# Finer three-way column split of the last pair's product, gating, tanh and store in the gated recurrence kernel

A Trainium2 kernel in raw Bass, reviewed for correctness before it was run.

## The reference

~~~python
import numpy as np
import jax
import jax.numpy as jnp
def _softmax(x, axis=-1):
    return jax.nn.softmax(x, axis=axis)
def _gelu(x):
    return jax.nn.gelu(x, approximate=True)
def _silu(x):
    return jax.nn.silu(x)
def _sigmoid(x):
    return jax.nn.sigmoid(x)
def _layernorm(x, axis=-1, eps=1e-05):
    m = jnp.mean(x, axis=axis, keepdims=True)
    v = jnp.var(x, axis=axis, keepdims=True)
    return (x - m) / jnp.sqrt(v + eps)
def _scatter_add(tgt, idx, src, axis=0):
    return tgt.at[idx].add(src)
def _segment_sum(src, seg, n):
    return jax.ops.segment_sum(src, seg, n)
kernel_name = 'mk_rec_standalone_d1_rec_r8_596371'
def setup_inputs(seed: int=0):
    np.random.seed(seed)
    _w = jnp.asarray
    def _rec_inputs():
        import jax
        import jax.numpy as jnp
        _rk = jax.random.key(seed)
        r_state = -0.000928989 + 1.00043 * jax.random.normal(jax.random.fold_in(_rk, 1), (2048, 256), jnp.float32)
        r_token = jax.random.randint(jax.random.fold_in(_rk, 2), (2048,), 49, 31986, jnp.int32)
        return (r_state, r_token)
    r_state, r_token = _rec_inputs()
    def _L0_rec_setup():
        import jax, jax.numpy as jnp
        import numpy as np
        VOCAB = 4000
        HIDDEN = 256
        NLAYERS = 6
        BATCH = 512
        key = jax.random.key(seed)
        k1, k2, k3, k4 = jax.random.split(key, 4)
        state = jax.random.normal(k1, (BATCH, HIDDEN), dtype=jnp.float32)
        token = jax.random.randint(k2, (BATCH,), 0, VOCAB, dtype=jnp.int32)
        ih = jax.random.normal(k3, (NLAYERS, VOCAB, HIDDEN), dtype=jnp.float32) * 0.02
        hh = jax.random.normal(k4, (NLAYERS, HIDDEN, HIDDEN), dtype=jnp.float32) * 0.02
        return {'state': state, 'token': token, 'ih': ih, 'hh': hh}
    _L0_rec_all = _L0_rec_setup()
    _L0_rec_in = {k: v for k, v in _L0_rec_all.items() if k in ('ih', 'hh')}
    del _L0_rec_all
    return {'r_state': r_state, 'r_token': r_token, 'L0_rec_ih': _L0_rec_in['ih'], 'L0_rec_hh': _L0_rec_in['hh']}
def reference(r_state, r_token, L0_rec_ih, L0_rec_hh):
    import jax
    import jax.numpy as jnp
    def _L0_rec_ref(state, token, ih, hh):
        import jax, jax.numpy as jnp
        import numpy as np
        VOCAB = 4000
        HIDDEN = 256
        NLAYERS = 6
        BATCH = 512
        n_layers = ih.shape[0]
        for i in range(n_layers):
            gate = ih[i][token]
            state = jnp.tanh(state + jnp.matmul(state, hh[i]) * gate)
        return state
    y = _L0_rec_ref(r_state, r_token, L0_rec_ih, L0_rec_hh)
    return y
_drawn_inputs = setup_inputs
def setup_inputs(seed=0):
    import zlib
    import numpy as np
    out = dict(_drawn_inputs(seed))
    spreads = {}
    factors = {'L0_rec_ih': 3.854, 'L0_rec_hh': 3.835}
    for name, (base, spread) in spreads.items():
        noise = np.random.default_rng([zlib.crc32(name.encode()), seed]).standard_normal(out[name].shape)
        drawn = base * np.exp(spread * noise) if base else spread * noise
        out[name] = jnp.asarray(drawn.astype(out[name].dtype))
    for name, factor in factors.items():
        out[name] = (out[name] * factor).astype(out[name].dtype)
    return out
~~~

## The kernel before

This version passed the check below.

~~~python
import concourse.bass as bass
from concourse import mybir
from contextlib import ExitStack
def gated_recurrence(nc, token, state_cols, state_rows, weights, gate_first, gate_later, gate_rows, out):
    fp32, fp16 = mybir.dt.float32, mybir.dt.float16
    i32, u32 = mybir.dt.int32, mybir.dt.uint32
    ALU = mybir.AluOpType
    ACT = mybir.ActivationFunctionType
    P = 128
    ROWS = token.shape[0]
    LAYERS, _, KC, HID = weights.shape
    VOCAB = gate_rows.shape[0]
    TILES = ROWS // P
    PAIR = 2
    PAIRS = TILES // PAIR
    LAST = LAYERS - 1
    SPLIT = LAYERS - 1
    order = [(l, q) for l in range(LAYERS) for q in range(PAIRS)]
    at = {lq: i for i, lq in enumerate(order)}
    STEPS = len(order)
    END = STEPS - 1
    DMA_PAIRS = (1, 3, 5, 7)
    PE_INSTEAD = ((4, 7),)
    TURN_LAG = 3
    HEAD_LAG, HEAD_ROWS_LAG = 3, 1
    REST_LAG, REST_ROWS_LAG = 5, 3
    LAST_ON_DVE = (2, 6, 7)
    MORE_ON_DVE = ()
    FIRST = (0, 1, 2, 3)
    GATHERS = (4, 5, 6, 7, 8, 9, 10, 11, 12, 13, 14, 15, 0, 1, 2, 3)
    ACT_FILLS = {-1: (5, 8, 10, 12, 13, 14, 15), 1: (0,), 2: (1,)}
    DVE_FILLS = {-1: (4, 6, 7), 0: (9,), 1: (11,), 3: (2, 3)}
    GROUPS = ((0, 1), (1, SPLIT))
    SUMS_AT = {0: 0, 2: 1, 3: 2, 4: 3, 6: 4}
    TOTALS_AT = {4: 0, 8: 1}
    SCALES_AT = {2: 0, 8: 1}
    HEADS_AT = {3: 0, 9: 1, 17: 2, 25: 3, 33: 4}
    RESTS_AT = {5: 0, 11: 1, 19: 2, 27: 3, 35: 4}
    WARM = 3
    TOP = 14
    STATE_SCALE = float(2 ** 15)
    MANTISSA, BIAS = 23, 127
    INDEX_STEPS, SCALE_STEPS = 3, 4
    LOAD_LAG = 8
    AHEAD = 2
    WEIGHTS_WITH = {0: (0, 1), 1: (2,), 2: (3,), 3: (4,), 7: (5,)}
    ROW_BANKS = 3
    PRODUCTS, TURNED, COPIES = 3, 2, 2
    def by_dma(i):
        return order[i][0] < LAST and order[i][1] in DMA_PAIRS and order[i] not in PE_INSTEAD
    def by_pe(i):
        return order[i][0] < LAST and not by_dma(i)
    def on_pool(i):
        layer, q = order[i]
        return layer > 0 and not (layer == LAST and q in LAST_ON_DVE) and order[i] not in MORE_ON_DVE
    def pe_turns(i):
        return sum(by_pe(n) for n in range(i + 1))
    def dma_turns(i):
        return sum(by_dma(n) for n in range(i + 1))
    def pool_adds(i):
        return sum(on_pool(n) for n in range(i + 1))
    def vector_adds(i):
        return i + 1 - pool_adds(i)
    def landed(l, q):
        return 16 * sum(by_dma(at[n, q]) for n in range(l + 1))
    def cuts(i):
        return [slice(j, j + 1) for j in range(PAIR)] if i == END else [slice(0, PAIR)]
    with ExitStack() as ctx:
        def sb(name, shape, dt):
            return ctx.enter_context(nc.sbuf_tensor(name, shape, dt))
        def ps(name, shape, dt):
            return ctx.enter_context(nc.psum_tensor(name, shape, dt))
        def sem(name):
            return ctx.enter_context(nc.semaphore(name))
        state = sb("state", [P, TILES, HID], fp32)
        first_cols = sb("first_cols", [P, PAIRS, KC, PAIR * P], fp32)
        split_cols = sb("split_cols", [P, PAIRS, 2, PAIR, KC, P], fp16)
        split_rows = sb("split_rows", [P, PAIRS, 2, PAIR, HID], fp16)
        gates = sb("gates", [P, TILES, LAYERS, HID], fp32)
        last_rows = sb("last_rows", [P, LAYERS * HID], fp32)
        sums = sb("sums", [P, PAIRS, PAIR, HID], fp32)
        last_row = sums[0:1, PAIRS - ROW_BANKS:].rearrange("p q j h -> p (q j h)")
        w_full = sb("w_full", [P, LAYERS, KC * HID], fp32)
        w_head = sb("w_head", [P, SPLIT, KC * HID], fp16)
        w_rest = sb("w_rest", [P, SPLIT, KC * HID], fp16)
        w_abs = sb("w_abs", [P, KC * HID], fp32)
        w_sum = sb("w_sum", [P, SPLIT], fp32)
        w_total = sb("w_total", [P, SPLIT], fp32)
        w_expo = sb("w_expo", [P, SPLIT], i32)
        w_up = sb("w_up", [P, SPLIT], i32)
        w_down = sb("w_down", [P, SPLIT], i32)
        ones = sb("ones", [P, P], fp32)
        ident = sb("ident", [P, P], fp32)
        tok = sb("tok", [P, TILES], i32)
        wrap = sb("wrap", [P, TILES], fp32)
        tok_wrapped = sb("tok_wrapped", [P, TILES], fp32)
        index = sb("index", [P, TILES], u32)
        limit = sb("limit", [P, 1], i32)
        limit_f = sb("limit_f", [P, 1], fp32)
        products = [ps(f"products{n}", [P, PAIR, HID], fp32) for n in range(PRODUCTS)]
        turned = [ps(f"turned{n}", [P, PAIR, KC, P], fp32) for n in range(TURNED)]
        copies = [ps(f"copies{n}", [P, PAIR, HID], fp32) for n in range(COPIES)]
        spare = ps("spare", [P, PAIR, HID], fp32)
        row_banks = [turned[0][:, :, :, :].rearrange("p j k r -> p (j k r)"),
                     turned[1][:, :, :, :].rearrange("p j k r -> p (j k r)"),
                     copies[0][:, :, :].rearrange("p j h -> p (j h)")]
        tok_in = sem("tok_in")
        last_in = sem("last_in")
        w_in = [sem(f"w_in{l}") for l in range(LAYERS)]
        cols_in = [sem(f"cols_in{q}") for q in range(PAIRS)]
        rows_in = [sem(f"rows_in{q}") for q in range(PAIRS)]
        first_in = [sem(f"first_in{q}") for q in range(PAIRS)]
        gates_in = [sem(f"gates_in{q}") for q in range(PAIRS)]
        row_repeated = sem("row_repeated")
        last_rows_ready = sem("last_rows_ready")
        act_filled = sem("act_filled")
        vector_filled = sem("vector_filled")
        ident_zero = sem("ident_zero")
        ident_ready = sem("ident_ready")
        limit_ready = sem("limit_ready")
        ones_ready = sem("ones_ready")
        index_steps = sem("index_steps")
        scale_steps = sem("scale_steps")
        w_sum_ready = sem("w_sum_ready")
        total_ready = sem("total_ready")
        w_head_ready = sem("w_head_ready")
        w_rest_ready = sem("w_rest_ready")
        product_ready = sem("product_ready")
        gated_ready = sem("gated_ready")
        vector_added = sem("vector_added")
        pool_added = sem("pool_added")
        state_ready = sem("state_ready")
        turned_ready = sem("turned_ready")
        turned_in = [sem(f"turned_in{q}") for q in range(PAIRS)]
        copy_ready = sem("copy_ready")
        head_ready = sem("head_ready")
        rest_ready = sem("rest_ready")
        head_rows_ready = sem("head_rows_ready")
        rest_rows_ready = sem("rest_rows_ready")
        stored = sem("stored")
        def pair_rows(t, q):
            return t[:, PAIR * q:PAIR * (q + 1), :]
        def product_bank(i, cut):
            return spare if cut.stop - cut.start < PAIR and cut.start > 0 else products[i % PRODUCTS]
        def turned_bank(i):
            return turned[(pe_turns(i) - 1) % TURNED]
        def copy_bank(i):
            return copies[(dma_turns(i) - 1) % COPIES]
        block = ctx.enter_context(nc.Block())
        @block.sync
        def _(sp):
            def load_cols(q):
                sp.dma_start(first_cols[:, q].rearrange("p c r -> p (c r)"),
                             state_cols[q].rearrange("k c r -> k (c r)")).then_inc(cols_in[q], 16)
            def load_rows(q):
                sp.dma_start(pair_rows(state, q), pair_rows(state_rows, q)).then_inc(rows_in[q], 16)
            def load_weights(l):
                sp.dma_start(w_full[:, l], weights[l].rearrange("p c n -> p (c n)")).then_inc(w_in[l], 16)
            def load_pair(q):
                if q >= AHEAD:
                    sp.wait_ge(rows_in[q - AHEAD], 16)
                load_cols(q)
                if q == 0:
                    load_weights(0)
                load_rows(q)
                for l in WEIGHTS_WITH.get(q, ()):
                    if l > 0:
                        load_weights(l)
            sp.dma_start(tok[:, :], token.rearrange("(p t) -> p t", t=TILES)).then_inc(tok_in, 16)
            sp.dma_start(last_row[:, :], gate_rows[VOCAB - 1:VOCAB]).then_inc(last_in, 16)
            for i in range(STEPS):
                if i < PAIRS:
                    load_pair(i)
                if i >= LOAD_LAG and by_dma(i - LOAD_LAG):
                    q = order[i - LOAD_LAG][1]
                    sp.wait_ge(rest_rows_ready, dma_turns(i - LOAD_LAG))
                    sp.dma_start_transpose(split_cols[:, q].rearrange("p s j k r -> p (s j k) r"),
                                           split_rows[:, q].rearrange("p s j n -> p (s j n)")).then_inc(turned_in[q], 16)
            out_v = out.rearrange("(p t) h -> p t h", t=TILES)
            stores = 0
            for i in range(STEPS):
                layer, q = order[i]
                if layer == LAST:
                    for n, cut in enumerate(cuts(i)):
                        stores += 1
                        sp.wait_ge(state_ready, i + 1 + n)
                        sp.dma_start(pair_rows(out_v, q)[:, cut], pair_rows(state, q)[:, cut]).then_inc(stored, 16)
            sp.wait_ge(stored, 16 * stores)
        @block.gpsimd
        def _(pool):
            nc.gpsimd.iota(limit[:, :], pattern=[[0, 1]], base=VOCAB - 1, channel_multiplier=1).then_inc(limit_ready, 1)
            nc.gpsimd.memset(ident[:, :], 0.0).then_inc(ident_zero, 1)
            pool.wait_ge(ident_zero, 1)
            nc.gpsimd.affine_select(out=ident[:, :], in_=ident[:, :], compare_op=ALU.not_equal, fill=1.0,
                                    base=0, pattern=[[-1, P]], channel_multiplier=1).then_inc(ident_ready, 1)
            pool.wait_ge(index_steps, INDEX_STEPS)
            by_act = [t for tiles in ACT_FILLS.values() for t in tiles]
            by_vector = [t for tiles in DVE_FILLS.values() for t in tiles]
            def offset(t):
                return bass.IndirectOffsetOnAxis(ap=index[:, t:t + 1], axis=0)
            for t in FIRST:
                pool.indirect_dma_start(gates[:, t, 0, :], None, gate_first, offset(t)).then_inc(first_in[t // PAIR], 16)
            for t in GATHERS:
                if t in by_act:
                    pool.wait_ge(act_filled, by_act.index(t) + 1)
                else:
                    pool.wait_ge(vector_filled, by_vector.index(t) + 1)
                if t in FIRST:
                    pool.indirect_dma_start(gates[:, t, 1:, :].rearrange("p l h -> p (l h)"), None, gate_later, offset(t),
                                            bounds_check=VOCAB - 1, oob_is_err=False).then_inc(gates_in[t // PAIR], 16)
                else:
                    pool.indirect_dma_start(gates[:, t].rearrange("p l h -> p (l h)"), None, gate_rows, offset(t),
                                            bounds_check=VOCAB - 1, oob_is_err=False).then_inc(gates_in[t // PAIR], 16)
            for i in range(STEPS):
                if on_pool(i):
                    q = order[i][1]
                    pool.wait_ge(gated_ready, i + 1)
                    nc.gpsimd.tensor_tensor(sums[:, q], sums[:, q], pair_rows(state, q),
                                            ALU.add).then_inc(pool_added, 1)
        @block.tensor
        def _(pe):
            def first_product(q, j, bank):
                for k in range(KC):
                    last = nc.tensor.matmul(bank[:, j, :], first_cols[:, q, k, j * P:(j + 1) * P],
                                            w_full[:, 0, k * HID:(k + 1) * HID],
                                            start=(k == 0), stop=(k == KC - 1))
                return last
            def split_product(l, q, j, bank):
                terms = [(s, w, k) for k in range(KC) for s, w in ((0, w_head), (0, w_rest), (1, w_head))]
                for n, (s, w, k) in enumerate(terms):
                    last = nc.tensor.matmul(bank[:, j, :], split_cols[:, q, s, j, k, :],
                                            w[:, l - 1, k * HID:(k + 1) * HID],
                                            start=(n == 0), stop=(n == len(terms) - 1))
                return last
            def product(i):
                layer, q = order[i]
                if layer == 0:
                    pe.wait_ge(cols_in[q], 16)
                    if i == 0:
                        pe.wait_ge(w_in[0], 16)
                elif by_dma(at[layer - 1, q]):
                    pe.wait_ge(turned_in[q], landed(layer - 1, q))
                else:
                    pe.wait_ge(rest_ready, pe_turns(at[layer - 1, q]))
                if layer > 0 and i == min(at[layer, p] for p in range(PAIRS)):
                    pe.wait_ge(w_rest_ready, layer)
                if i >= PRODUCTS:
                    pe.wait_ge(gated_ready, i + 1 - PRODUCTS)
                for cut in cuts(i):
                    bank = product_bank(i, cut)
                    for j in range(cut.start, cut.stop):
                        last = first_product(q, j, bank) if layer == 0 else split_product(layer, q, j, bank)
                    last.then_inc(product_ready, 1)
            def turn(i):
                q = order[i][1]
                pe.wait_ge(state_ready, i + 1)
                if pe_turns(i) > TURNED:
                    pe.wait_ge(rest_ready, pe_turns(i) - TURNED)
                for j in range(PAIR):
                    for k in range(KC):
                        last = nc.tensor.transpose(turned_bank(i)[:, j, k, :],
                                                   state[:, PAIR * q + j, k * P:(k + 1) * P], ident[:, :])
                last.then_inc(turned_ready, 1)
            def totals(group):
                lo, hi = GROUPS[group]
                pe.wait_ge(w_sum_ready, hi)
                nc.tensor.matmul(spare[:, 0, lo:hi], ones[:, :], w_sum[:, lo:hi],
                                 start=True, stop=True).then_inc(total_ready, 1)
            pe.wait_ge(ones_ready, 1)
            for _ in range(WARM):
                nc.tensor.matmul(spare[:, 0, 0:P], ones[:, :], ones[:, :], start=True, stop=True)
            pe.wait_ge(last_in, 16)
            for n in range(ROW_BANKS):
                nc.tensor.matmul(row_banks[n], ones[0:1, :], last_row[:, n * PAIR * HID:(n + 1) * PAIR * HID],
                                 start=True, stop=True).then_inc(row_repeated, 1)
            pe.wait_ge(ident_ready, 1)
            for i in range(STEPS):
                product(i)
                if i in TOTALS_AT:
                    totals(TOTALS_AT[i])
                if i >= TURN_LAG and by_pe(i - TURN_LAG):
                    turn(i - TURN_LAG)
        @block.scalar
        def _(act):
            def fill(t):
                act.wait_ge(last_rows_ready, ROW_BANKS)
                lo = 1 if t in FIRST else 0
                nc.scalar.activation(gates[:, t, lo:, :].rearrange("p l h -> p (l h)"), last_rows[:, lo * HID:],
                                     ACT.Copy).then_inc(act_filled, 1)
            def w_sums(l):
                act.wait_ge(w_in[1 + l], 16)
                if l >= 1:
                    act.wait_ge(w_sum_ready, l)
                nc.scalar.activation(w_abs[:, :], w_full[:, 1 + l, :], ACT.Abs,
                                     accum_out=w_sum[:, l:l + 1]).then_inc(w_sum_ready, 1)
            def w_make_head(l):
                act.wait_ge(scale_steps, (1 if l == 0 else 2) * SCALE_STEPS)
                nc.scalar.activation(w_head[:, l, :], w_full[:, 1 + l, :], ACT.Copy,
                                     scale=w_up[:, :].bitcast(fp32)[:, l:l + 1]).then_inc(w_head_ready, 1)
            def make_head(i):
                q = order[i][1]
                act.wait_ge(turned_ready, pe_turns(i))
                nc.scalar.activation(split_cols[:, q, 0], turned_bank(i)[:, :, :, :], ACT.Copy,
                                     scale=STATE_SCALE).then_inc(head_ready, 1)
            def make_head_rows(i):
                q = order[i][1]
                act.wait_ge(copy_ready, dma_turns(i))
                nc.scalar.activation(split_rows[:, q, 0], copy_bank(i)[:, :, :], ACT.Copy,
                                     scale=STATE_SCALE).then_inc(head_rows_ready, 1)
            def new_state(i):
                q = order[i][1]
                if on_pool(i):
                    act.wait_ge(pool_added, pool_adds(i))
                else:
                    act.wait_ge(vector_added, vector_adds(i))
                for n, cut in enumerate(cuts(i)):
                    if n >= 1:
                        act.wait_ge(vector_added, vector_adds(i) + n)
                    nc.scalar.activation(pair_rows(state, q)[:, cut], sums[:, q, cut], ACT.Tanh).then_inc(state_ready, 1)
                if by_dma(i):
                    if dma_turns(i) > COPIES:
                        act.wait_ge(rest_rows_ready, dma_turns(i) - COPIES)
                    nc.scalar.activation(copy_bank(i)[:, :, :], sums[:, q], ACT.Tanh).then_inc(copy_ready, 1)
            for t in ACT_FILLS[-1]:
                fill(t)
            for i in range(STEPS):
                if i >= HEAD_LAG and by_pe(i - HEAD_LAG):
                    make_head(i - HEAD_LAG)
                if i >= HEAD_ROWS_LAG and by_dma(i - HEAD_ROWS_LAG):
                    make_head_rows(i - HEAD_ROWS_LAG)
                new_state(i)
                for t in ACT_FILLS.get(i, ()):
                    fill(t)
                if i in SUMS_AT:
                    w_sums(SUMS_AT[i])
                if i in HEADS_AT:
                    w_make_head(HEADS_AT[i])
        @block.vector
        def _(dve):
            def fill(t):
                dve.wait_ge(last_rows_ready, ROW_BANKS)
                lo = 1 if t in FIRST else 0
                nc.vector.tensor_copy(gates[:, t, lo:, :].rearrange("p l h -> p (l h)"),
                                      last_rows[:, lo * HID:]).then_inc(vector_filled, 1)
            def scales(group):
                lo, hi = GROUPS[group]
                done = group * SCALE_STEPS
                dve.wait_ge(total_ready, group + 1)
                nc.vector.tensor_scalar(w_total[:, lo:hi], spare[:, 0, lo:hi], 2.0 ** -90, None,
                                        ALU.max).then_inc(scale_steps, 1)
                dve.wait_ge(scale_steps, done + 1)
                nc.vector.tensor_scalar(w_expo[:, lo:hi], w_total[:, lo:hi].bitcast(i32), 0x7F800000, None,
                                        ALU.bitwise_and).then_inc(scale_steps, 1)
                dve.wait_ge(scale_steps, done + 2)
                nc.vector.tensor_scalar(w_up[:, lo:hi], w_expo[:, lo:hi], -1.0,
                                        float((2 * BIAS + TOP) << MANTISSA),
                                        ALU.mult, ALU.add).then_inc(scale_steps, 1)
                nc.vector.tensor_scalar(w_down[:, lo:hi], w_expo[:, lo:hi], -float((TOP + 15) << MANTISSA), None,
                                        ALU.add).then_inc(scale_steps, 1)
            def w_make_rest(l):
                dve.wait_ge(w_head_ready, l + 1)
                nc.vector.scalar_tensor_tensor(out=w_rest[:, l, :], in0=w_full[:, 1 + l, :],
                                               scalar=w_up[:, :].bitcast(fp32)[:, l:l + 1], in1=w_head[:, l, :],
                                               op0=ALU.mult, op1=ALU.subtract).then_inc(w_rest_ready, 1)
            def gated(i, n, cut):
                layer, q = order[i]
                dve.wait_ge(product_ready, i + 1 + n)
                if layer == 0:
                    dve.wait_ge(first_in[q] if PAIR * q in FIRST else gates_in[q], 16 * PAIR)
                elif layer == 1 and PAIR * q in FIRST:
                    dve.wait_ge(gates_in[q], 16 * PAIR)
                product = product_bank(i, cut)[:, cut]
                g = pair_rows(gates, q)[:, cut, layer, :]
                if layer == 0:
                    nc.vector.tensor_tensor(sums[:, q, cut], product, g, ALU.mult).then_inc(gated_ready, 1)
                else:
                    down = w_down[:, :].bitcast(fp32)[:, layer - 1:layer]
                    nc.vector.scalar_tensor_tensor(out=sums[:, q, cut], in0=product, scalar=down, in1=g,
                                                   op0=ALU.mult, op1=ALU.mult).then_inc(gated_ready, 1)
            def add_state(i, n, cut):
                layer, q = order[i]
                dve.wait_ge(gated_ready, i + 1 + n)
                if layer == 0:
                    dve.wait_ge(rows_in[q], 16)
                nc.vector.tensor_tensor(sums[:, q, cut], sums[:, q, cut], pair_rows(state, q)[:, cut],
                                        ALU.add).then_inc(vector_added, 1)
            def make_rest(i):
                q = order[i][1]
                dve.wait_ge(head_ready, pe_turns(i))
                nc.vector.scalar_tensor_tensor(out=split_cols[:, q, 1], in0=turned_bank(i)[:, :, :, :],
                                               scalar=STATE_SCALE, in1=split_cols[:, q, 0], op0=ALU.mult,
                                               op1=ALU.subtract).then_inc(rest_ready, 1)
            def make_rest_rows(i):
                q = order[i][1]
                dve.wait_ge(head_rows_ready, dma_turns(i))
                nc.vector.scalar_tensor_tensor(out=split_rows[:, q, 1], in0=copy_bank(i)[:, :, :], scalar=STATE_SCALE,
                                               in1=split_rows[:, q, 0], op0=ALU.mult,
                                               op1=ALU.subtract).then_inc(rest_rows_ready, 1)
            nc.vector.memset(ones[:, :], 1.0).then_inc(ones_ready, 1)
            dve.wait_ge(limit_ready, 1)
            nc.vector.tensor_copy(limit_f[:, :], limit[:, :]).then_inc(limit_ready, 1)
            dve.wait_ge(tok_in, 16)
            nc.vector.tensor_scalar(wrap[:, :], tok[:, :], 0.0, float(VOCAB), ALU.is_lt,
                                    ALU.mult).then_inc(index_steps, 1)
            dve.wait_ge(index_steps, 1)
            nc.vector.tensor_tensor(tok_wrapped[:, :], tok[:, :], wrap[:, :], ALU.add).then_inc(index_steps, 1)
            dve.wait_ge(index_steps, 2)
            dve.wait_ge(limit_ready, 2)
            nc.vector.tensor_scalar(index[:, :], tok_wrapped[:, :], 0.0, limit_f[:, 0:1], ALU.max,
                                    ALU.min).then_inc(index_steps, 1)
            for n in range(ROW_BANKS):
                dve.wait_ge(row_repeated, n + 1)
                nc.vector.tensor_copy(last_rows[:, n * PAIR * HID:(n + 1) * PAIR * HID],
                                      row_banks[n]).then_inc(last_rows_ready, 1)
            for t in DVE_FILLS[-1]:
                fill(t)
            for i in range(STEPS):
                for n, cut in enumerate(cuts(i)):
                    gated(i, n, cut)
                    if n == 0 and i >= REST_LAG and by_pe(i - REST_LAG):
                        make_rest(i - REST_LAG)
                    if n == 0 and i >= REST_ROWS_LAG and by_dma(i - REST_ROWS_LAG):
                        make_rest_rows(i - REST_ROWS_LAG)
                    if not on_pool(i):
                        add_state(i, n, cut)
                for t in DVE_FILLS.get(i, ()):
                    fill(t)
                if i in SCALES_AT:
                    scales(SCALES_AT[i])
                if i in RESTS_AT:
                    w_make_rest(RESTS_AT[i])
def kernel(**inputs):
    import numpy as _np
    import concourse.bacc as _bacc
    from concourse import mybir as _mybir
    from concourse.bass_utils import run_bass_kernel_spmd as _run
    state = _np.asarray(inputs["r_state"])
    token = _np.asarray(inputs["r_token"])
    ih = _np.asarray(inputs["L0_rec_ih"])
    hh = _np.asarray(inputs["L0_rec_hh"])
    rows, hid = state.shape
    layers, vocab, _ = ih.shape
    tiles, chunks = rows // 128, hid // 128
    gate_rows = ih.transpose(1, 0, 2).reshape(vocab, layers * hid)
    gate_first = _np.concatenate([gate_rows[:, :hid], _np.repeat(gate_rows[-1:, :hid], 127, axis=0)])
    host = {
        "token": token,
        "state_cols": state.reshape(128, tiles // 2, 2, chunks, 128).transpose(1, 4, 3, 2, 0).reshape(
            tiles // 2, 128, chunks, 256),
        "state_rows": state.reshape(128, tiles, hid),
        "weights": hh.reshape(layers, chunks, 128, hid).transpose(0, 2, 1, 3),
        "gate_first": gate_first,
        "gate_later": gate_rows[:, hid:],
        "gate_rows": gate_rows,
    }
    nc = _bacc.Bacc("TRN2", target_bir_lowering=False, num_devices=1)
    arrays, args = {}, []
    for name, a in host.items():
        a = _np.ascontiguousarray(a)
        arrays[f"in_{name}"] = a
        args.append(nc.dram_tensor(f"in_{name}", a.shape, _mybir.dt.from_np(a.dtype), kind="ExternalInput").ap())
    args.append(nc.dram_tensor("out_0", (rows, hid), _mybir.dt.float32, kind="ExternalOutput").ap())
    gated_recurrence(nc, *args)
    r = _run(nc, [arrays], core_ids=[0])
    return r.results[0]["out_0"]
~~~

## The change

The last step's chain of product, gate, add, tanh and store cannot hide behind later work, so the change divides it more finely. The first tile of the last pair still goes as a whole. The second tile now goes as two 128-column halves, so that vector, scalar and store work on one half can begin while the other is still being produced. Each cut now carries a tile slice and a column slice through the sync, tensor, scalar and vector engines, and every earlier step keeps one full-width cut.

~~~diff
--- before.py
+++ after.py
@@ -62,10 +62,13 @@
     def vector_adds(i):
         return i + 1 - pool_adds(i)
     def landed(l, q):
         return 16 * sum(by_dma(at[n, q]) for n in range(l + 1))
+    ALL, LEFT, RIGHT = slice(0, HID), slice(0, HID // 2), slice(HID // 2, HID)
     def cuts(i):
-        return [slice(j, j + 1) for j in range(PAIR)] if i == END else [slice(0, PAIR)]
+        if i < END:
+            return [(slice(0, PAIR), ALL)]
+        return [(slice(0, 1), ALL), (slice(1, 2), LEFT), (slice(1, 2), RIGHT)]
     with ExitStack() as ctx:
         def sb(name, shape, dt):
             return ctx.enter_context(nc.sbuf_tensor(name, shape, dt))
         def ps(name, shape, dt):
@@ -140,9 +143,9 @@
         stored = sem("stored")
         def pair_rows(t, q):
             return t[:, PAIR * q:PAIR * (q + 1), :]
         def product_bank(i, cut):
-            return spare if cut.stop - cut.start < PAIR and cut.start > 0 else products[i % PRODUCTS]
+            return spare if cut[0].start > 0 else products[i % PRODUCTS]
         def turned_bank(i):
             return turned[(pe_turns(i) - 1) % TURNED]
         def copy_bank(i):
             return copies[(dma_turns(i) - 1) % COPIES]
@@ -183,9 +186,10 @@
                 if layer == LAST:
                     for n, cut in enumerate(cuts(i)):
                         stores += 1
                         sp.wait_ge(state_ready, i + 1 + n)
-                        sp.dma_start(pair_rows(out_v, q)[:, cut], pair_rows(state, q)[:, cut]).then_inc(stored, 16)
+                        sp.dma_start(pair_rows(out_v, q)[:, cut[0], cut[1]],
+                                     pair_rows(state, q)[:, cut[0], cut[1]]).then_inc(stored, 16)
             sp.wait_ge(stored, 16 * stores)
         @block.gpsimd
         def _(pool):
             nc.gpsimd.iota(limit[:, :], pattern=[[0, 1]], base=VOCAB - 1, channel_multiplier=1).then_inc(limit_ready, 1)
@@ -224,13 +228,13 @@
                     last = nc.tensor.matmul(bank[:, j, :], first_cols[:, q, k, j * P:(j + 1) * P],
                                             w_full[:, 0, k * HID:(k + 1) * HID],
                                             start=(k == 0), stop=(k == KC - 1))
                 return last
-            def split_product(l, q, j, bank):
+            def split_product(l, q, j, bank, cols):
                 terms = [(s, w, k) for k in range(KC) for s, w in ((0, w_head), (0, w_rest), (1, w_head))]
                 for n, (s, w, k) in enumerate(terms):
-                    last = nc.tensor.matmul(bank[:, j, :], split_cols[:, q, s, j, k, :],
-                                            w[:, l - 1, k * HID:(k + 1) * HID],
+                    last = nc.tensor.matmul(bank[:, j, cols], split_cols[:, q, s, j, k, :],
+                                            w[:, l - 1, k * HID + cols.start:k * HID + cols.stop],
                                             start=(n == 0), stop=(n == len(terms) - 1))
                 return last
             def product(i):
                 layer, q = order[i]
@@ -247,10 +251,11 @@
                 if i >= PRODUCTS:
                     pe.wait_ge(gated_ready, i + 1 - PRODUCTS)
                 for cut in cuts(i):
                     bank = product_bank(i, cut)
-                    for j in range(cut.start, cut.stop):
-                        last = first_product(q, j, bank) if layer == 0 else split_product(layer, q, j, bank)
+                    tiles, cols = cut
+                    for j in range(tiles.start, tiles.stop):
+                        last = first_product(q, j, bank) if layer == 0 else split_product(layer, q, j, bank, cols)
                     last.then_inc(product_ready, 1)
             def turn(i):
                 q = order[i][1]
                 pe.wait_ge(state_ready, i + 1)
@@ -315,9 +320,10 @@
                     act.wait_ge(vector_added, vector_adds(i))
                 for n, cut in enumerate(cuts(i)):
                     if n >= 1:
                         act.wait_ge(vector_added, vector_adds(i) + n)
-                    nc.scalar.activation(pair_rows(state, q)[:, cut], sums[:, q, cut], ACT.Tanh).then_inc(state_ready, 1)
+                    nc.scalar.activation(pair_rows(state, q)[:, cut[0], cut[1]], sums[:, q, cut[0], cut[1]],
+                                         ACT.Tanh).then_inc(state_ready, 1)
                 if by_dma(i):
                     if dma_turns(i) > COPIES:
                         act.wait_ge(rest_rows_ready, dma_turns(i) - COPIES)
                     nc.scalar.activation(copy_bank(i)[:, :, :], sums[:, q], ACT.Tanh).then_inc(copy_ready, 1)
@@ -368,22 +374,25 @@
                 if layer == 0:
                     dve.wait_ge(first_in[q] if PAIR * q in FIRST else gates_in[q], 16 * PAIR)
                 elif layer == 1 and PAIR * q in FIRST:
                     dve.wait_ge(gates_in[q], 16 * PAIR)
-                product = product_bank(i, cut)[:, cut]
-                g = pair_rows(gates, q)[:, cut, layer, :]
+                tiles, cols = cut
+                product = product_bank(i, cut)[:, tiles, cols]
+                g = pair_rows(gates, q)[:, tiles, layer, cols]
                 if layer == 0:
-                    nc.vector.tensor_tensor(sums[:, q, cut], product, g, ALU.mult).then_inc(gated_ready, 1)
+                    nc.vector.tensor_tensor(sums[:, q, tiles, cols], product, g, ALU.mult).then_inc(gated_ready, 1)
                 else:
                     down = w_down[:, :].bitcast(fp32)[:, layer - 1:layer]
-                    nc.vector.scalar_tensor_tensor(out=sums[:, q, cut], in0=product, scalar=down, in1=g,
+                    nc.vector.scalar_tensor_tensor(out=sums[:, q, tiles, cols], in0=product, scalar=down, in1=g,
                                                    op0=ALU.mult, op1=ALU.mult).then_inc(gated_ready, 1)
             def add_state(i, n, cut):
                 layer, q = order[i]
                 dve.wait_ge(gated_ready, i + 1 + n)
                 if layer == 0:
                     dve.wait_ge(rows_in[q], 16)
-                nc.vector.tensor_tensor(sums[:, q, cut], sums[:, q, cut], pair_rows(state, q)[:, cut],
+                tiles, cols = cut
+                nc.vector.tensor_tensor(sums[:, q, tiles, cols], sums[:, q, tiles, cols],
+                                        pair_rows(state, q)[:, tiles, cols],
                                         ALU.add).then_inc(vector_added, 1)
             def make_rest(i):
                 q = order[i][1]
                 dve.wait_ge(head_ready, pe_turns(i))
~~~

## The check

The check is the build for the chip, then a run in the instruction-level simulator with its race detector on. The run must end, and the outputs must be finite and agree with the reference within bounds. The ways it can end:

A. it passes
B. a data race: two accesses to the same memory (SBUF, PSUM or DRAM) that nothing orders, a PSUM bank conflict among them
C. a semaphore race: a wait that different increments can meet, or an increment or clear that is not ordered with a wait and can change what the wait sees
D. deadlock or hang: instructions wait on each other for ever, whether the build finds the cycle, the simulator stops, or the run times out
E. NaN or inf turns up in an output or on the way
F. wrong values: finite, but they differ from the reference by more than the check allows
G. a read of memory that was never written or still holds another tile's data, or an access out of bounds
H. the build refuses the kernel: no space, an operand or instruction that the hardware rules do not allow, or a check of the builder such as low-precision accumulation
I. the chip stops the program with an error

## The review, before the run

**PSUM at the last step (highest risk).** END is 47, layer 5, pair 7. The cuts are tile 0 ALL, tile 1 LEFT and tile 1 RIGHT.

`product_bank` returns `spare if cut[0].start > 0 else products[i % PRODUCTS]`. Tile 0 goes to `products[2]`, while LEFT and RIGHT both go to `spare`. `spare` is [128, 2, 256] fp32, which is 2 KiB per partition, so it is one bank. LEFT occupies `spare[:, 1, 0:128]` and RIGHT occupies `spare[:, 1, 128:256]`, on all four quadrants.

TensorE runs six LEFT matmuls, raises `product_ready` to 49, and goes straight on to six RIGHT matmuls. There is no wait inside `for cut in cuts(i)`. VectorE's `gated(47, 1, LEFT)` waits for `product_ready` of `i + 1 + n` = 49 and then reads `spare`. RIGHT's completion is only signalled by 50. Nothing orders the RIGHT writes against the LEFT read.

The bytes are disjoint but the bank is shared. The Trainium skill's page "PSUM — Partial Sum Buffer" says a TensorE write and a VectorE read of one bank and quadrant collide even at disjoint columns.

The old version had two cuts in two banks, so the PE never wrote a bank that VectorE could be reading.

Could other waits close this? `pe.wait_ge(gated_ready, i + 1 - PRODUCTS)` asks for 45, before any END gating. The `rest_ready` wait concerns step 39's operand. TensorE may in practice run far enough ahead to finish RIGHT before VectorE has gated and added tile 0. That is timing, not an order, and a happens-before detector at bank level would report it.

**PSUM values.** RIGHT's `start=(n == 0)` clears written bits over the whole bank but leaves the data. LEFT's accumulation has already ended, so its numbers survive. A collision aside, the sums are right.

**Earlier use of `spare`.** The last `totals` runs on the PE at step 8, and `scales(1)` reads it on VectorE at step 8. TensorE's wait for `gated_ready` 45 comes long after that read. Safe.

**`products[2]`.** Its last user is step 44, and `gated_ready` 45 covers that read. Safe.

**Semaphore counts.**
- `product_ready`: 47 + 3 = 50; waits at 48, 49, 50.
- `gated_ready`: the same three increments; `add_state` waits `i + 1 + n`. Pool's last wait is for an earlier step, so it is unaffected.
- `vector_added`: step 47 is on VectorE because 7 is in `LAST_ON_DVE`. ScalarE waits `vector_adds(47)`, then +1 and +2, matching three adds.
- `state_ready`: 50 at the end; stores wait 48, 49, 50.
- `stored`: 7 + 3 = 10 DMAs; the final wait is 160.

No hang is visible.

**SBUF.** ScalarE's tanh on LEFT reads `sums` LEFT and writes `state` LEFT, while VectorE touches only RIGHT columns. The bytes are disjoint. Each `add_state` waits for its own gating, and each tanh for its own add.

**Shapes and indices.** `w[:, l - 1, k * HID + cols.start:k * HID + cols.stop]` gives 128 columns for a half and the original 256 for ALL. Output, product, gate, sum and state slices are all [128, 1, 128] for a half. Layer 0 never sees a half. The output DMA moves 512-byte runs on 128 partitions. Dtypes, scales and the order of the six terms are unchanged, and every output column is stored once.

**Least trust:** `product_bank`, whose test looks only at the tile slice and gives both column halves the same bank.

Chances: A 16%, B 77%, C 1%, D 1%, E 1%, F 2%, G 1%, H 1%, I 0%.

Forecast: B.

## The result

The version failed with a data race.

~~~text
PsumBankConflict: PSUM bank conflict (core 0): DVE READ(spare) and the earlier PE WRITE(spare) both use PSUM bank 7, partitions 0-31, and nothing orders them: the earlier instruction is PE instruction #610 and engine DVE is only synchronized with PE instructions through #604. Two engines may not access one 2048-byte PSUM bank within the same 32-partition quadrant at the same time, reads included and whether or not their bytes overlap (here partitions 0-127 on PE and 0-127 on DVE): the bank is one single-ported RAM per partition and the hardware does not arbitrate. On trn2 the NEFF runs to completion and NRT reports TRAINIUM_NC_ERROR_TYPE_PSUM_COLLISION (NRT_EXEC_COMPLETED_WITH_ERR, code 1004), a colliding read can return corrupted data and a colliding Activation or DVE write is mostly dropped; measured for every pairing of a PE write, an Activation read or write and a DVE read or write in one block, clean across quadrants and across banks. Order the two with a semaphore wait, or put them on different banks. (neuron-cc's scheduler fences such pairs, in a pass concourse does not run; Tile serializes the accesses to each PSUM bank.)
Prior Instruction I-1055 :  PE Matmult out=[dt.float32@spare_set+384:[[512, 128], [1, 128]]] in=[dt.float16@w_head_set+2432:[[2560, 128], [1, 128]], dt.float16@split_cols_set+8064:[[8192, 128], [1, 128]]] start_tensor_calc=False stop_tensor_calc=True tile_size=(128, 128) tile_position=(0, 0)  update:S[product_ready]++1
Current Instruction I-1589 : DVE TensorScalarPtr wait:S[product_ready]>=49 out=[dt.float32@sums_set+3840:[[4096, 128], [1, 128]]] in=[dt.float32@spare_set+256:[[512, 128], [1, 128]], dt.float32@w_down_set+4:[[5, 128], [1, 1]], dt.float32@gates_set+24320:[[24576, 128], [1, 128]]] op0=AluOpType.mult reverse0=False op1=AluOpType.mult reverse1=False apply_transpose=False is_tensor_scalar_addr=False is_scalar_tensor_tensor=True is_tensor_tensor_scan=False negate_second_output=False  update:S[gated_ready]++1
~~~

## The repair

A later version passed the same check. Against the failing version:

~~~diff
--- before.py
+++ after.py
@@ -144,6 +144,8 @@
         def pair_rows(t, q):
             return t[:, PAIR * q:PAIR * (q + 1), :]
         def product_bank(i, cut):
+            if cut[1].start > 0:
+                return copies[0]
             return spare if cut[0].start > 0 else products[i % PRODUCTS]
         def turned_bank(i):
             return turned[(pe_turns(i) - 1) % TURNED]
~~~

## Why

**The fault.** `cuts(END)` now returns `[(slice(0, 1), ALL), (slice(1, 2), LEFT), (slice(1, 2), RIGHT)]`. The bank choice, `return spare if cut[0].start > 0 else products[i % PRODUCTS]`, looks only at the tile slice. LEFT and RIGHT therefore both land in `spare`. That tensor is `[P, PAIR, HID]` in fp32, 2048 bytes per partition, so the two column halves share one bank in all four quadrants.

At step 47 TensorE runs `for cut in cuts(i)` with no wait inside the loop. Tile 0 raises `product_ready` to 48, LEFT to 49 and RIGHT to 50. VectorE's gating of LEFT waits for `i + 1 + n` = 49. The last LEFT matmul supplies that value, and the six RIGHT matmuls follow it in the PE queue. The VectorE progress that TensorE waits for at this step is `gated_ready` 45, which covers gating through step 44, and the `rest_ready` count for step 39's operand, which VectorE raises in trip 44. The RIGHT writes and the LEFT read are thus unordered in both directions.

The message shows this arithmetic. The PE write is at `spare_set+384`, which is 256 + 128: tile 1, right half, with the stop flag and the increment of `product_ready`. The VectorE read is at `spare_set+256`, the left half, and carries `wait:S[product_ready]>=49`. VectorE is synchronized through PE instruction #604 and the write is #610. The gap is the six terms of `split_product` for RIGHT. The bytes are disjoint; the conflict is over the bank.

**The repair.** The lines `if cut[1].start > 0:` and `return copies[0]` move RIGHT to another bank. `product(i)` and `gated` both call `product_bank`, so writer and reader move together. TensorE then writes `copies[0]` while VectorE may read LEFT from `spare`. No two engines can meet in one bank there, so this is a cure and not a way of silencing the check. The later version passed.

All eight banks were already taken: three `products`, two `turned`, two `copies` and `spare`. The repair therefore had to borrow one, and `copies[0]` is free by then. There are 19 DMA turns: four pairs over five layers, less the one in `PE_INSTEAD`. Turn 19 is layer 4, pair 5, step 37, and `(19 - 1) % COPIES` is 0, so it uses `copies[0]`.

ScalarE writes that copy in trip 37 and reads it in `make_head_rows` in trip 38. VectorE reads it in `make_rest_rows` in trip 40, after waiting for `head_rows_ready`. VectorE's gating of step 44 comes later in its own order, and TensorE waits for that through `gated_ready` 45 before step 47. So the wait that failed to protect `spare` does protect `copies[0]`. After the RIGHT matmuls nothing uses that bank except the gating of RIGHT, which waits for 50.

The rest of the three-way cut stands unchanged in the passing version: the column slices in `split_product`, the gating, the adds, the tanh and the stores. None of it caused the failure.

**Another way, not run.** A `pe.wait_ge(gated_ready, END + 2)` before RIGHT would keep `spare` and order the accesses. TensorE could then not write RIGHT until LEFT had been gated.

**Not settled.** The message proves missing order, not overlap in time: it names the PE write as the earlier instruction. How often the two would meet in time is not shown.

## On a chip

It could do harm on a chip: the Trainium skill's page "PSUM — Partial Sum Buffer" says a TensorE write and a VectorE read of one bank and quadrant collide even at disjoint columns, ending in status 1004 with wrong data possible in the read. That happens only if the RIGHT matmuls are still running while VectorE reads LEFT. No chip run is shown, so whether this kernel's timing brings them together is open.

## The review in hindsight

The forecast was right in letter and in place. The deciding step was to judge sharing by bank and not by bytes: "LEFT occupies `spare[:, 1, 0:128]` and RIGHT occupies `spare[:, 1, 128:256]`, on all four quadrants." It then set the wait of 49 against the increments 49 and 50 and found nothing between them.

The review also looked for a wait that might close the gap. It found only `gated_ready` 45 and the `rest_ready` wait for step 39's operand, and it rightly refused to count TensorE's likely head start as an order. The remark that RIGHT's `start` clears written bits without spoiling LEFT's data kept this apart from a wrong-values forecast. The passing version keeps the semaphore counts and slices that the review called safe.

## What to carry to other kernels

When a PSUM result is cut into finer pieces so that one engine can start early, give each piece that is read while a later one is being written its own bank, or add a wait between them. Disjoint columns in one bank are not enough, because a conflict is by bank and 32-partition quadrant. After adding a dimension to a cut, check every helper that chooses a buffer from it, since a test on the old dimension alone sends new pieces to the same place. When all eight banks are in use, find each engine's last access to the bank to be borrowed, read or write, the wait that covers it, and any later use of that bank.
